# A change to a kernel

A Trainium2 kernel in raw Bass. Each change is traced through the code before it is run; then its result is given, and at the end why.

## The inputs

From the reference program:

~~~python
kernel_name = 'mk_recurrent_d1_jaxref_r8_3ea9d3'
~~~

The reference program's inputs, by name, type and shape:

~~~text
L0_attn_x: float32 [4, 512, 128]
L0_attn_Wq: float32 [8, 128, 128]
L0_attn_Wk: float32 [8, 128, 128]
L0_attn_Wv: float32 [8, 128, 128]
L0_ffn_ln_g: float32 [128]
L0_ffn_ln_b: float32 [128]
L0_ffn_w_qkv: float32 [3072, 128]
L0_ffn_w_lo: float32 [128, 1024]
L0_ffn_rt_q: float32 [2, 128]
L0_ffn_rt_kv: float32 [2, 128]
L0_ffn_qnorm_g: float32 [2, 128]
L0_ffn_cnorm_g: float32 [2, 128]
L0_ffn_null_kv: float32 [2, 2, 16, 1, 64]
L0_ffn_w_q: float32 [2, 1024, 128]
L0_ffn_w_kv: float32 [2, 2048, 128]
L0_ffn_w_out: float32 [2, 128, 1024]
~~~

## The kernel

This version passes the check below. Parts that the changes do not touch are left out, as marked.

~~~python
from contextlib import ExitStack
import numpy as np
import concourse.bass as bass
from concourse import mybir
P = 128
B, N, D = 4, 512, 128
BLK = N // P
NB = B * BLK
HA = 8
DH = 64
H = 16
PAIRS = H // 2
# ... lines 13 to 16 left out
G = 2
# ... lines 18 to 30 left out
SCALE = DH**-0.5
# ... lines 32 to 41 left out
def shape_constants():
    f = np.float32
    c = {}
    c["ident"] = np.eye(P, dtype=f)
# ... lines 46 to 85 left out
CONSTS = ["ident", "causal", "cos", "sin", "window", "rmask", "rinvk", "half", "eps", "iota", "base", "own", "fold"]
def build(nc, dram, out):
    ctx = ExitStack()
    with ctx:
# ... lines 90 to 99 left out
        ident = sb("ident", [P, P])
# ... lines 101 to 105 left out
        windowf = sb("windowf", [P, BLK * P])
        windowb = sb("windowb", [P, BLK * P], BF16)
        windowx = sb("windowx", [P, BLK * P], BF16)
        rmask = sb("rmask", [P, CTX])
        rinvk = sb("rinvk", [P, 1])
        half = sb("half", [P, 3])
        eps = sb("eps", [P, 2, NITER])
        iota = sb("iota", [P, CTX])
        base = sb("base", [P, 1])
        own = sb("own", [P, H])
        fold = sb("fold", [P, NQ])
        lng = sb("lng", [P, 1])
        lnb = sb("lnb", [P, 1])
        qg = sb("qg", [P, G])
        nkv = sb("nkv", [P, 2, G, PAIRS])
        cg = sb("cg", [P, G])
        cgs = sb("cgs", [P, G])
        rtq = sb("rtq", [P, G])
        rtk = sb("rtk", [P, G])
        NK = sb("NK", [P, G, H])
        NKT = sb("NKT", [H, G, D])
        NV = sb("NV", [H, G, D])
        gscr = sb("gscr", [P, D])
        RS = sb("RS", [P, CTX])
        RU = sb("RU", [P, CTX])
        RE = sb("RE", [P, CTX])
        rsmax = sb("rsmax", [P, 1])
        rm = sb("rm", [P, 1])
        rna = sb("rna", [P, 1])
        rsum = sb("rsum", [P, 1])
        rln = sb("rln", [P, 1])
        rm8 = sb("rm8", [P, 8])
        qhalf = sb("qhalf", [P, P])
        chosen = sb("chosen", [P, KV_ROWS], mybir.dt.uint32)
        xrows = nc.dram_tensor("xrows", (B * N, D), F32, kind="Internal").ap()
        qrow_t = sb("qrow_t", [P, Q_ROWS])
        qcode = sb("qcode", [P, BLK, G * B])
        rcount = sb("rcount", [P, BLK, G * B])
        rcnt = sb("rcnt", [P, BLK, B])
        EARLY = 14848
        early = sb("early", [P, EARLY])
        STAGE = 13824
        stage = sb("stage", [P, STAGE])
        def part(region, at, shape):
            size = int(np.prod(shape))
            names = "abcdef"[:len(shape)]
            v = region[:, at:at + size]
            if len(shape) == 1:
                return v, at + size
            spec = f"p ({' '.join(names)}) -> p {' '.join(names)}"
            return v.rearrange(spec, **{n: s for n, s in zip(names, shape)}), at + size
        o = 0
        xnT, o = part(early, o, [B, N])
        xlnT, o = part(early, o, [B, N])
        wqk, o = part(early, o, [2, 2, PAIRS // 2, P])
        wv, o = part(early, o, [PAIRS, P])
        bo, o = part(early, o, [PAIRS, D])
        dead_in_b = o
        GA, o = part(early, o, [HA, D])
        wvT, o = part(early, o, [HA, D])
        after_b = o
        wqk_in, o = part(early, o, [PAIRS, 2, 2, 2, DH // 2])
        assert o <= EARLY, o
# ... lines 169 to 178 stand in the diff
        nvb, o = part(stage, o, [G, PAIRS, H])
        routed_weights = o
        cq, o = part(stage, o, [G * PAIRS, D])
        ck, o = part(stage, o, [G * PAIRS, D])
        cv, o = part(stage, o, [G * PAIRS, D])
        co, o = part(stage, o, [G * PAIRS, D])
        assert o <= STAGE, o
        stats = sb("stats", [P, NB, 6])
        mv = sb("mv", [P, NB, 2])
        var3 = sb("var3", [P, 3, NB])
        rs3 = sb("rs3", [P, 3, NB])
        tmp3 = sb("tmp3", [P, 3, NB])
        o = 0
        yT, o = part(stage, o, [2, N])
        vN, o = part(stage, o, [2, BLK, D])
        simA, o = part(stage, o, [2, 3, N])
        assert o <= before_routed, o
        end_of_a = o
        o = 0
        pB, o = part(stage, o, [2, NW, P])
        pTB, o = part(stage, o, [NW, P])
        vS, o = part(stage, o, [2, BLK, P])
        vB, o = part(stage, o, [2, BLK, P])
        assert o <= before_routed, o
        o = routed_weights
        rc, o = part(stage, o, [2, 2, N])
        rs, o = part(stage, o, [2, 2, N])
        end_of_rope = o - B * KV_SETS * D
        axB, o = part(stage, STAGE - 2 * N, [2, N])
        rot, o = part(early, 0, [2, 2, N])
        qkT, o = part(early, after_b, [2, 2, 2, N])
        assert o <= EARLY, o
        nmB = sb("nmB", [P, 2, NW])
        rsB = sb("rsB", [P, 2, NW])
        riB = sb("riB", [P, NW])
        o = 0
        qsel, o = part(early, o, [G, B, 2 * P])
        pC, o = part(early, o, [3, 4, P])
        U, o = part(early, o, [WQ, H, NQ])
        assert o <= dead_in_b - PAIRS * D, o
        OHQ, o = part(early, dead_in_b, [NB, P])
        assert o <= after_b, o
        axC, o = part(early, after_b, [H, WQ, NQ])
        pTC, o = part(early, o, [2, 4 * P])
        assert o <= EARLY, o
        o = 0
        oT, o = part(stage, o, [B, BLK, G, W])
        OHS, o = part(stage, o, [2, BLK, P])
        oN, o = part(stage, o, [2, BLK, D])
        sN, o = part(stage, o, [2, BLK, D])
        assert o <= routed_weights, o
        o = before_routed
        XT, o = part(stage, o, [2, P])
        XN, o = part(stage, o, [6, D])
        res, o = part(stage, o, [NB, D])
        XF, o = part(stage, end_of_rope, [G * B, KV_SETS, D])
        yN, o = part(stage, end_of_rope + G * B * KV_SETS * D, [2, BLK, D])
        assert o <= STAGE, o
        eN, _ = part(stage, end_of_rope + (G * B * KV_SETS - 2 * BLK) * D, [2, BLK, D])
        nsC = sb("nsC", [P, G, B, WQ + 1, 4])
        nmC = sb("nmC", [P, 3, 4])
        dnC = sb("dnC", [P, 3, 4])
# ... lines 241 to 246 left out
        ps = ctx.enter_context(nc.psum_tensor("ps", [P, 8, N], F32))
        s_x = [sem(f"s_x{b}") for b in range(B)]
        s_ident = sem("s_ident")
        s_const = sem("s_const")
# ... lines 251 to 254 left out
        s_wb = sem("s_wb")
        s_wv = sem("s_wv")
# ... lines 257 to 265 left out
        s_xh2 = sem("s_xh2")
# ... lines 267 to 269 left out
        prep_out = sem("prep_out")
        prep_in = sem("prep_in")
# ... lines 272 to 281 left out
        y_out = sem("y_out")
        y_in = sem("y_in")
# ... lines 284 to 307 left out
        ax_in = sem("ax_in")
        out_done = sem("out_done")
        loc_in = sem("loc_in")
        code_out = sem("code_out")
        qcode_in = sem("qcode_in")
        ohq_in = sem("ohq_in")
        qsel_out = sem("qsel_out")
        qsel_in = sem("qsel_in")
        oT_zero = sem("oT_zero")
        u_out = sem("u_out")
        u_act = sem("u_act")
        u_dve = sem("u_dve")
        null_out = sem("null_out")
        null_in = sem("null_in")
        s_rows = sem("s_rows")
        chosen_in = sem("chosen_in")
        gathered = [sem(f"gathered_{i}") for i in range(G * B)]
        xn_in = sem("xn_in")
        xt_out = sem("xt_out")
        xt_in = sem("xt_in")
        csim_out = sem("csim_out")
        cmax_in = sem("cmax_in")
        cexp_in = sem("cexp_in")
        cnorm_in = sem("cnorm_in")
        cpT_out = sem("cpT_out")
        cpT_in = sem("cpT_in")
        cax_out = sem("cax_out")
        cax_in = sem("cax_in")
        pn16_in = sem("pn16_in")
        pnT_out = sem("pnT_out")
        pnT_in = sem("pnT_in")
        cout_out = sem("cout_out")
        cout_in = sem("cout_in")
        ft_out = sem("ft_out")
        ft_in = sem("ft_in")
        fin_out = sem("fin_out")
        y_ready = sem("y_ready")
        ohq_scaled = sem("ohq_scaled")
        oN_half = sem("oN_half")
        rcnt_in = sem("rcnt_in")
        e_ready = sem("e_ready")
        res_in = sem("res_in")
        s_out = sem("s_out")
        N_CONST = 2 + 5 + 1
        N_LATE = len(CONSTS) - 1 - 5 + 3
        def at_least(eng, s, n):
            if not isinstance(n, int) or n > 0:
                eng.wait_ge(s, n)
        def sweep(eng, n, body):
            body(0, True, False)
            with eng.Fori(1, n - 1) as i:
                body(i, False, False)
            body(n - 1, False, True)
        def sequences(eng, body):
            body(0, 0, 0, None)
            for g in range(G):
                if g > 0:
                    body(g, 0, g * B, (g - 1, B - 1, g * B - 1))
                with eng.Fori(1, B) as b:
                    body(g, b, b + g * B, (g, b - 1, b + (g * B - 1)))
        LAST = (G - 1, B - 1, G * B - 1)
        A_STEPS = [[(m, m * P, m * P, (m + 1) * P) for m in range(BLK)],
                   [(0, 0, P, N), (2, 3 * P, 3 * P, N)],
# ... lines 371 to 376 stand in the diff
        PLACED = 2 * 2 * 16
        W2C_LATE = 8
        W2C_IN_A = 8 - W2C_LATE
        W_NULL, W_W2C = 2 * UNITS, 2 * UNITS + 1
        @block.sync
        def _(sp):
            xv = dram["x"].rearrange("b (k p) d -> p (b k) d", p=P)
            def load_x(b):
                sp.dma_start(x[:, b * BLK:(b + 1) * BLK, :], xv[:, b * BLK:(b + 1) * BLK, :]).then_inc(s_x[b], 16)
            def load_scores(half8):
                heads = slice(HA // 2 * half8, HA // 2 * (half8 + 1))
                sp.dma_start(aq[:, heads, :], dram["Wq"][heads].rearrange("h e d -> e h d")).then_inc(s_wa[half8], 16)
                sp.dma_start(ak[:, heads, :], dram["Wk"][heads].rearrange("h e d -> e h d")).then_inc(s_wa[half8], 16)
            for b in range(B):
                load_x(b)
            load_scores(0)
            load_scores(1)
            sp.dma_start(ident[:], dram["ident"]).then_inc(s_ident, 16)
            sp.dma_start(rtq[:], dram["rt_q"]).then_inc(s_rtw, 16)
            sp.dma_start(rtk[:], dram["rt_kv"]).then_inc(s_rtw, 16)
            sp.dma_start(bv, dram["bv"]).then_inc(s_wb, 16)
            sp.dma_start(wvT, dram["WvT"]).then_inc(s_wv, 16)
            sp.dma_start(lng[:], dram["ln_g"]).then_inc(s_const, 16)
            sp.dma_start(lnb[:], dram["ln_b"]).then_inc(s_const, 16)
            early_tiles = {"rmask": rmask, "causal": causal, "rinvk": rinvk, "half": half, "eps": eps}
            for name, t in early_tiles.items():
                sp.dma_start(t[:], dram[name]).then_inc(s_const, 16)
            sp.dma_start(cg[:], dram["cg"]).then_inc(s_const, 16)
            sp.dma_start(qg[:], dram["qg"]).then_inc(s_late, 16)
            sp.dma_start(nkv[:], dram["null"]).then_inc(s_late, 16)
            late_tiles = {"cos": cos, "sin": sin, "window": windowf, "iota": iota, "base": base, "own": own, "fold": fold}
            for name, t in late_tiles.items():
                sp.dma_start(t[:], dram[name]).then_inc(s_late, 16)
            sp.dma_start(bo, dram["bo"]).then_inc(s_late, 16)
            for t, name, landed in ((cq, "cq", s_wc), (ck, "ck", s_wc), (cv, "cv", s_wo), (co, "co", s_wo)):
                sp.dma_start(t, dram[name]).then_inc(landed, 16)
            sp.dma_start(wqk_in.rearrange("p a k h f d -> p a (k h f d)"), dram["wqk"]).then_inc(s_wqk, 16)
            sp.wait_ge(logits_in, 1)
            for w in range(WQ):
                sp.dma_start(RS[Q_AT + G * B * w:Q_AT + G * B * (w + 1), 0:W],
                             RU[Q_AT:Q_AT + G * B, W * w:W * (w + 1)]).then_inc(s_spread, 16)
            sp.wait_ge(s_xhat, B)
            sp.dma_start(xrows.rearrange("(c p) d -> p c d", p=P), xhat[:]).then_inc(s_rows, 16)
            def place(j, qk, a):
                sp.wait_ge(rot_in, 2 * (2 * j + qk + 1))
                for f in range(2):
                    for h in range(2):
                        at, to = W * a + DH // 2 * h, DH * h + DH // 2 * f
                        sp.dma_start(qkT[to:to + DH // 2, j % 2, qk, a, :],
                                     rot[at:at + DH // 2, qk, f, :]).then_inc(qk_placed[qk][a], 16)
            for j in range(NG):
                if j >= 2:
                    for h in range(2):
                        sp.wait_ge(sim_out[h], 4 * (j - 1))
                for qk, a in ((0, 0), (1, 0), (0, 1), (1, 1)) if j == 0 else ((0, 0), (0, 1), (1, 0), (1, 1)):
                    place(j, qk, a)
            ov = out.rearrange("b (k p) d -> p (b k) d", p=P)
            for b in range(B - 1):
                sp.wait_ge(res_in, b + 1)
                sp.dma_start(ov[:, b * BLK:(b + 1) * BLK, :], res[:, b * BLK:(b + 1) * BLK, :]).then_inc(s_out, 16)
            for hf in range(2):
                at = slice((B - 1) * BLK + 2 * hf, (B - 1) * BLK + 2 * hf + 2)
                sp.wait_ge(res_in, B + hf)
# ... lines 440 to 442 left out
        def _(pool):
# ... lines 444 to 448 left out
            pool.tensor_copy(identb[:], ident[:])
# ... lines 450 to 462 left out
            pool.wait_ge(prep_in, J_GA + 2)
# ... lines 464 to 480 left out
            for qk in range(2):
                for f in range(2):
                    to = wqk[:, qk, f].rearrange("p j (a h d) -> p (j a) h d", a=2, h=2)
                    t = pool.tensor_scalar(to, wqk_in[:, :, qk, :, f, :], (SCALE, 1.0)[qk], None, ALU.mult)
# ... lines 485 to 533 left out
                if u + 1 < NU:
                    shifted(u + 1)
                if u + 4 < NU:
                    add(u + 4)
                if u < B:
                    pick_columns(u)
                if u == B:
                    pool.wait_ge(chosen_in, 1)
                if B <= u < B + B * KV_SETS:
                    gather(0, (u - B) // KV_SETS, 1 + (u - B) % KV_SETS)
            pool.drain()
            def fetch(g, b, k):
                it = g * B + b
                at_least(pool, cax_out, (it - 1) * WQ + k + 2)
                pool.tensor_copy(XN[:, k, :], xhat[:, b * BLK, :] if k == 0 else
                                 XF[:, (1 - g) * B + b, k - 1, :]).then_inc(xn_in, 1)
            pool.wait_ge(roped, NU)
            for g in range(G):
                for b in range(B):
                    it = g * B + b
                    pool.wait_ge(gathered[it], 16 * KV_SETS)
                    for k in range(KV_SETS + 1):
                        fetch(g, b, k)
                        if 1 <= it <= B and k > 0:
                            gather(1, it - 1, k)
                    if it == 0:
                        pool.wait_ge(loc_in, B)
                        pool.memset(oT[:], 0.0).then_inc(oT_zero, 1)
                        pool.wait_ge(qsel_out, B)
                        for c in range(NB):
                            at = OHQ[:, c, :]
                            t = pool.tensor_scalar(at, at, rcnt[:, c % BLK, c // BLK:c // BLK + 1], None, ALU.mult)
                        t.then_inc(ohq_scaled, 1)
        @block.tensor
        def _(pe):
            def bank(i, n=1):
                return ps[:, i] if n == 1 else ps[:, i:i + n]
            def job(k):
                at_least(pe, prep_in, k - 3)
                return bank(4 + k % 4)
            def product(to, j, lhs, rhs):
                for k in range(4):
                    h = 8 * (j // 2) + 2 * k + j % 2
                    rows = slice(DH * (h % 2), DH * (h % 2 + 1))
                    t = pe.matmul(to[:, k * D:(k + 1) * D], lhs[rows, h // 2, :], rhs[rows, h // 2, :],
                                  start=True, stop=True)
                return t
            for j in range(2):
                pe.wait_ge(s_wa[j], 32)
                to = job(J_GA + j)
                for k in range(4):
                    t = pe.matmul(to[:, k * D:(k + 1) * D], aq[:, 4 * j + k, :], ak[:, 4 * j + k, :],
                                  start=True, stop=True)
                t.then_inc(prep_out, 1)
            pe.wait_ge(s_ident, 16)
            for b in range(B):
                to = job(J_XNT + b)
                pe.wait_ge(s_xn, b + 1)
                for k in range(BLK):
                    t = pe.transpose(to[:, k * P:(k + 1) * P], xn[:, b * BLK + k, :], ident[:])
                t.then_inc(prep_out, 1)
            pe.wait_ge(prep_in, J_XNT + B)
            pe.wait_ge(s_rt, 1)
# ... lines 597 to 617 stand in the diff
            clear_sums(0)
            def a_y(h, b, jobs=0):
                u = 4 * h + b
                pe.wait_ge(g_loaded, h + 1)
                at_least(pe, v_in, u)
                if jobs:
                    pe.wait_ge(w_in, min(jobs, W_W2C + W2C_IN_A))
                pe.matmul(bank(7), gscr[:], xnT[:, b, :], start=True, stop=True).then_inc(y_out, 1)
            def a_v(h, b):
                u = 4 * h + b
                pe.wait_ge(y_in, u + 1)
                for k in range(BLK):
                    t = pe.matmul(ps[:, 7, k * D:(k + 1) * D], xnT[:, b, k * P:(k + 1) * P],
                                  wvT[:, bass.ds(h, 1), :].rearrange("p o d -> p (o d)"), start=True, stop=True)
                t.then_inc(v_out, 1)
            def a_scores(h, b, s):
                u = 4 * h + b
                if s == 0:
                    pe.wait_ge(y_in, u + 1)
                if s == 0:
                    at_least(pe, diag_in, u)
                else:
                    at_least(pe, relu_in, 2 * u + s - 2)
                for m, at, q0, q1 in A_STEPS[s]:
                    t = pe.matmul(ps[:, 4 + s, at:at + q1 - q0], xnT[:, b, m * P:(m + 1) * P],
                                  yT[:, b % 2, q0:q1], start=True, stop=True)
                t.then_inc(sc_out, 1)
            def a_sums(h, b, s):
                u = 4 * h + b
                if s == 0:
                    pe.wait_ge(v_in, u + 1)
                    pe.wait_ge(diag_in, u + 1)
                else:
                    pe.wait_ge(relu_in, 2 * u + s)
                for m, at, q0, q1 in A_STEPS[s]:
                    t = pe.matmul(ps[:, b, q0:q1], vN[:, b % 2, m, :], simA[:, b % 2, s, at:at + q1 - q0],
                                  start=False, stop=False, skip_group_check=True)
                return t
            def weights(job, prior):
                pe.wait_ge(v_in, prior)
                at_least(pe, w_in, job)
                if job == W_NULL:
                    pe.wait_ge(s_wc, 32)
                    pe.wait_ge(s_wo, 32)
                    pe.wait_ge(s_null, 1)
                    for p in range(PAIRS):
                        for i, (null, w) in enumerate(((nkb, cq), (nkb, cq), (nvb, co), (nvb, co))):
                            g = i % G
                            t = pe.matmul(ps[NQ * i:NQ * i + H, 7, 0:P], null[:, g, p, :], w[:, g * PAIRS + p, :],
                                          start=(p == 0), stop=(p == PAIRS - 1))
                            if p == PAIRS - 1 and i < 3:
                                t.then_inc(nulls_out, 1)
                else:
                    t = product(bank(7), job - W_W2C, cv, co)
                t.then_inc(w_out, 1)
            def score_weights(job, prior):
                pe.wait_ge(v_in, prior)
                at_least(pe, w_in, job)
                if job == 0:
                    pe.wait_ge(s_wc, 32)
                for k in range(4):
                    for j, i in ((job, 7), (job + 1, 3)):
                        h = 8 * (j // 2) + 2 * k + j % 2
                        rows = slice(DH * (h % 2), DH * (h % 2 + 1))
                        t = pe.matmul(ps[:, i, k * D:(k + 1) * D], cq[rows, h // 2, :], ck[rows, h // 2, :],
                                      start=True, stop=True)
                        if k == 3:
                            t.then_inc(w_out, 1)
            def close(b):
                pe.matmul(bank(b), identb[:], zerob[:], start=False, stop=True).then_inc(pv_done, 1)
            def b_project(s):
                j, qk = divmod(s, 2)
                b, p = divmod(2 * j, PAIRS)
                if s > 0:
                    pe.wait_ge(roped, s)
# ... lines 693 to 700 stand in the diff
                    more = not (last and b == UNITS - 1)
                    at = W_W2C + 2 * b
                    jobs = (at, at + 1) if last and 2 * b < W2C_IN_A else ()
                    ready = (0, 4, 6, 8)[b] if first else 0
                    a_scores(h, b, 0)
                    if b > 0:
                        a_sums(h, b - 1, 2)
                    elif not first:
                        a_sums(h - 1, UNITS - 1, 2)
                    if last and b > 0:
                        close(b - 1)
                    if not more:
                        pe.wait_ge(s_wq, 1)
                        pe.wait_ge(sT_in, 2)
# ... lines 715 to 720 stand in the diff
                    if first and b == 1:
                        pe.wait_ge(logits_in, 1)
                    if first and b > 0:
                        clear_sums(b)
                    a_sums(h, b, 0)
                    if first:
                        if b == 0:
                            score_weights(0, prior=4 * h + b + 2)
                    elif jobs and more:
                        weights(jobs[0], prior=4 * h + b + 2)
                    elif more:
                        a_v(nh, nb)
                    a_scores(h, b, 2)
                    a_sums(h, b, 1)
                    if jobs and more:
                        weights(jobs[1], prior=4 * h + b + 2)
                    if first and b < UNITS - 1:
                        score_weights(2 * b + 2, prior=4 * h + b + 2)
                    if first and b == UNITS - 1:
                        weights(W_NULL, prior=4 * h + b + 2)
            sweep(pe, HA, head)
            b_project(1)
            a_sums(HA - 1, UNITS - 1, 2)
            close(UNITS - 1)
            def code_columns():
                pe.wait_ge(codes, 2)
                pe.wait_ge(w_in, W_NULL + 1)
                pe.transpose(ps[:, 4, 0:KV_ROWS], RE[0:KV_ROWS, 0:NKV], ident[0:KV_ROWS, 0:KV_ROWS])
                rows = slice(Q_AT, Q_AT + Q_ROWS)
                for g in range(G):
                    pe.transpose(ps[:, 5, W + g * H:W + (g + 1) * H], NKT[:, g, :], ident[0:H, 0:H])
                pe.transpose(ps[:, 5, 0:Q_ROWS], qhalf[rows, :], ident[rows, rows]).then_inc(code_out, 1)
            def b_values(u):
                b, p = divmod(u, PAIRS)
                if u == 0:
                    pe.wait_ge(sT_in, UNITS - 1)
                if u >= 2:
                    pe.wait_ge(pT_in, 2 * (u - 1))
                for k in range(BLK):
                    t = pe.matmul(ps[:, 2, k * P:(k + 1) * P], xlnT[:, b, k * P:(k + 1) * P],
                                  wv[:, p, :], start=True, stop=True)
                t.then_inc(vB_out, 1)
            def b_scores(u):
                if u > 0:
                    pe.wait_ge(exp_in, 2 * u)
                for h, odd in ((0, 0), (1, 1), (0, 1), (1, 0)):
                    rows = slice(DH * h, DH * (h + 1))
                    pe.matmul(ps[W * odd:W * (odd + 1), 4 + h, :], identb[rows, rows],
                              (windowb if odd == h else windowx)[rows, :], start=True, stop=True)
                j, a = divmod(u, 2)
                for qk in range(2):
                    pe.wait_ge(qk_placed[qk][a], PLACED * (j + 1))
                qT, flat = qkT[:, j % 2, 0, a, :], qkT[:, j % 2, 1, a, :]
                kT = flat.rearrange("p (r i t) -> p r i t", r=2, t=W)
                for i in range(BLK):
                    for h, odd in ((0, 0), (1, 1), (0, 1), (1, 0)):
                        rows = slice(DH * h, DH * (h + 1))
                        w = 2 * i + odd
                        if odd or i == 0:
                            keys = kT[rows, :, i, :]
                        else:
                            keys = flat[rows, W * i:W * (i + 4)].rearrange("p (c t) -> p c t", t=W)[:, 0:4:3, :]
# ... lines 783 to 787 left out
            def b_turn_probs(u):
# ... lines 789 to 791 left out
                for h in range(2):
                    pe.wait_ge(norm_in, 2 * u + h + 1)
                    for i in range(BLK):
                        t = pe.transpose(ps[:, 2 + h, i * P:(i + 1) * P], pB[:, u % 2, BLK * h + i, :], ident[:])
# ... lines 796 to 810 left out
            def b_out(u):
                b, p = divmod(u, PAIRS)
# ... lines 813 to 815 left out
                for k in range(BLK):
                    to = slice(k * P, (k + 1) * P)
                    t = pe.matmul(ps[:, 7, to], axB[:, u % 2, to], bo[:, p, :], start=(p == 0 and k == 0),
                                  stop=(p == PAIRS - 1), skip_group_check=True)
# ... lines 820 to 830 left out
            def late_weights(n):
                for j in (n, n + 1):
                    pe.wait_ge(w_in, W_W2C + max(j - 1, W2C_IN_A))
                    product(bank(6 + j % 2), j, cv, co).then_inc(w_out, 1)
# ... lines 835 to 867 left out
            def turn(it, k):
                at_least(pe, xt_in, it * 6 + k)
                at_least(pe, xn_in, it * 6 + k + 1)
                pe.transpose(ps[:, 4, 0:P], XN[:, k, :], ident[:]).then_inc(xt_out, 1)
# ... lines 872 to 905 left out
            def turn_probs(it, w):
                pe.wait_ge(cnorm_in, it * WQ + w + 1)
                at_least(pe, cpT_in, it * WQ + w)
                for hg in range(4):
                    t = pe.transpose(ps[:, 3, hg * P:(hg + 1) * P], pC[:, w % 3, hg, :], ident[:])
# ... lines 911 to 985 left out
            def turn_back(b, early=True, late=True):
                at_least(pe, ft_in, 3 * b)
                if early:
                    for j in range(BLK):
                        to = slice(j * P, (j + 1) * P)
                        t = pe.transpose(ps[:, 4, to], OHQ[:, b * BLK + j, :], ident[:])
                    t.then_inc(ft_out, 1)
                    for j in range(BLK):
                        to = slice(j * P, (j + 1) * P)
                        t = pe.transpose(ps[:, 7, to], sT[:, b, to], ident[:])
                    t.then_inc(ft_out, 1)
                if late:
                    for j in range(BLK):
                        to = slice(j * P, (j + 1) * P)
                        t = pe.transpose(ps[:, 6, to], oT[:, b, j].rearrange("p g s -> p (g s)"), ident[:])
                    t.then_inc(ft_out, 1)
            def spread(b):
                pe.wait_ge(ft_in, 3 * b + 3)
                at_least(pe, y_ready, b)
                for j in range(BLK):
                    t = pe.matmul(ps[:, 5, j * P:(j + 1) * P], OHS[:, b % 2, j, :], oN[:, b % 2, j, :], start=True, stop=True)
                t.then_inc(fin_out, 1)
            def last_turn(b):
                pe.wait_ge(ft_in, 3 * b + 2)
                for hf in range(2):
                    for j in range(2):
                        t = pe.transpose(ps[:, (6, 4)[hf], j * P:(j + 1) * P],
                                         oT[:, b, 2 * hf + j].rearrange("p g s -> p (g s)"), ident[:])
                    t.then_inc(ft_out, 1)
            def last_spread(b):
                pe.wait_ge(y_ready, b)
                for hf in range(2):
                    pe.wait_ge((ft_in, oN_half)[hf], (3 * b + 3, 1)[hf])
                    for j in range(2):
                        t = pe.matmul(ps[:, (5, 3)[hf], j * P:(j + 1) * P], OHS[:, b % 2, 2 * hf + j, :],
                                      oN[:, b % 2, 2 * hf + j, :], start=True, stop=True)
                    t.then_inc(fin_out, 1)
            g, _, it = LAST
            turn_probs(it, 5)
            pe.wait_ge(ohq_scaled, 1)
            turn_back(0)
            mix(it, 4)
            turn_probs(it, 6)
            spread(0)
            mix(it, 5)
            null_probs(it)
            turn_back(1)
            mix(it, 6)
            spread(1)
            turn_back(2)
            project(g, it, 0)
            spread(2)
            turn_back(3, late=False)
            project(g, it, 1)
            pe.wait_ge(cout_in, G * B)
            last_turn(3)
            last_spread(3)
        @block.scalar
        def _(act):
            act.preload_act_table_set("natural_log_exp_and_others")
            act.wait_ge(s_var, 1)
            act.activation(tmp3[:, 0, :], var3[:, 0, :], ACT.Ln)
            act.drain()
# ... lines 1049 to 1055 stand in the diff
                                   ACT.Copy).then_inc(prep_in, 1)
            def by_half(to, j):
                at = 8 * (j // 2) + j % 2
                return to[:, at:at + 7:2, :]
            evacuate(J_GA, 2, GA)
            for b in range(B):
                act.activation(xnT[:, b, :], job(J_XNT + b), ACT.Copy).then_inc(prep_in, 1)
            act.wait_ge(s_var, 2)
# ... lines 1064 to 1075 stand in the diff
                else:
                    act.wait_ge(r_u, i)
                act.activation(RE[:], rmask[:] if first else RU[:], ACT.Exp, scale=eps[:, 0, bass.ds(i, 1)],
                               accum_out=rsum[:])
                act.drain()
                act.activation(rln[:], rsum[:], ACT.Ln, scale=rinvk[:, 0:1]).then_inc(r_l, 1)
            def a_y(h, b):
                act.wait_ge(y_out, 4 * h + b + 1)
                act.activation(yT[:, b % 2, :], ps[:, 7, :], ACT.Copy).then_inc(y_in, 1)
            def a_relu(h, b, s):
                act.wait_ge(sc_out, 3 * (4 * h + b) + s + 1)
                n = (N, 2 * P)[s - 1]
                act.activation(simA[:, b % 2, s, 0:n], ps[:, 4 + s, 0:n], ACT.Relu,
                               scale=1.0 / N).then_inc(relu_in, 1)
            def weights(job, at=7):
                act.wait_ge(w_out, job + 1)
                blocks = ps[:, at, :].rearrange("p (a b) -> p a b", b=D)
                if job == W_NULL:
                    act.wait_ge(nulls_out, 3)
                    for i in range(2 * G):
                        t = act.activation((NKT, NV)[i // G][:, i % G, :], ps[NQ * i:NQ * i + H, 7, 0:P], ACT.Copy)
                else:
                    to, gain, j = (G2, qg, job) if job < W_NULL else (W2C, cg, job - W_W2C)
                    g = j * G // 8
# ... lines 1100 to 1105 stand in the diff
                    if not (last and b == UNITS - 1):
                        a_y(*((h, b + 1) if b < UNITS - 1 else (h + 1, 0)))
                    busy = jobs is not None and not (last and 2 * b >= W2C_IN_A)
                    a_relu(h, b, 1)
                    if first and b == 0:
                        weights(0)
                        weights(1, 3)
                    elif busy and not first:
                        weights(jobs + 2 * b)
                    a_relu(h, b, 2)
                    if steps:
                        descend(4 * h + b, first=(first and b == 0))
                    if first and b < UNITS - 1:
                        weights(2 * b + 2)
                        weights(2 * b + 3, 3)
                    elif busy and not first:
                        weights(jobs + 2 * b + 1)
                if jobs == 0:
                    weights(W_NULL)
            head(0, first=True, steps=True, jobs=0)
            with act.Fori(1, STEP_HEADS) as h:
                head(h, steps=True)
            with act.Fori(STEP_HEADS, HA - 1) as h:
                head(h)
            head(HA - 1, last=True, jobs=W_W2C)
            def b_exp(u, h):
                act.wait_ge(max_in, 2 * u + h + 1)
                if h == 0 and u >= 2:
                    act.wait_ge(pT_out, 2 * (u - 1))
                for i in range(BLK):
                    at = BLK * h + i
                    t = act.activation(pB[:, u % 2, at, :], ps[:, 4 + h, i * P:(i + 1) * P], ACT.Exp,
                                       bias=nmB[:, u % 2, at:at + 1], accum_out=rsB[:, u % 2, at:at + 1])
                t.then_inc(exp_in, 1)
            def b_probs(u):
                for h in range(2):
                    act.wait_ge(pT_out, 2 * u + h + 1)
                    act.activation(pTB[:, BLK * h:BLK * (h + 1)], ps[:, 2 + h].rearrange("p (i n) -> p i n", n=P),
                                   ACT.Copy).then_inc(pT_in, 1)
            def b_mixed(u):
                act.wait_ge(ax_out, 2 * (u + 1))
                if u >= 2:
                    act.wait_ge(out_done, u - 1)
                act.activation(axB[:, u % 2, :], ps[:, 6, :], ACT.Copy).then_inc(ax_in, 1)
            def b_valued(u):
                act.wait_ge(vB_out, u + 1)
                act.activation(vB[:, u % 2], ps[:, 2, :].rearrange("p (k d) -> p k d", d=P), ACT.Copy).then_inc(vB_in, 1)
            def b_local(b):
                act.wait_ge(out_done, PAIRS * (b + 1))
                if b == 0:
                    act.wait_ge(rcnt_in, 1)
                for k in range(BLK):
                    to = slice(k * P, (k + 1) * P)
                    t = act.activation(loc[:, b, to], ps[:, 7, to], ACT.Copy, scale=rcnt[:, k, b:b + 1])
                t.then_inc(loc_in, 1)
            act.preload_act_table_set("exp_and_others")
            b_valued(0)
            for j in range(W2C_IN_A, 8):
                weights(W_W2C + j, 6 + j % 2)
            for u in range(NU):
                if u > 0:
                    b_probs(u - 1)
                b_exp(u, 0)
# ... lines 1169 to 1173 left out
                if u > 1 and u % PAIRS == 1:
                    b_local(u // PAIRS - 1)
            end = NU - 1
            def turned(it, k):
                act.wait_ge(xt_out, it * 6 + k + 1)
                act.activation(XT[:, k % 2, :], ps[:, 4, 0:P], ACT.Copy).then_inc(xt_in, 1)
            def expanded(g, it, s):
                act.wait_ge(u_out, it * 8 + s + 1)
                act.activation(U[:, :, 2 * s:2 * s + 2, :].rearrange("p w h q -> p h w q"),
                               ps[:, 0, 0:2 * WQ * NQ].rearrange("p (h w q) -> p h w q", h=2, q=NQ),
                               ACT.Copy, scale=cgs[:, g:g + 1]).then_inc(u_act, 1)
            def probs(it, w):
                n, k = (W if w == 0 else P), w % 3
                act.wait_ge(cmax_in, it * WQ + w + 1)
                for hg in range(4):
                    act.activation(pC[:, k, hg, 0:n], ps[:, 5 + k, hg * P:hg * P + n], ACT.Exp,
                                   bias=nmC[:, k, hg:hg + 1], accum_out=rsC[:, k, hg:hg + 1])
                act.activation(pnC[:, 4 * w:4 * w + 4], dnC[:, k, :], ACT.Exp).then_inc(cexp_in, 1)
            def probs_turned(it, w):
# ... lines 1193 to 1195 left out
                act.activation(pTC[0:n, w % 2, :], ps[0:n, 3, :], ACT.Copy).then_inc(cpT_in, 1)
            def mixed(it, w):
                act.wait_ge(cax_out, it * WQ + w + 1)
                act.activation(axC[:, :, w, :], ps[:, 2, :].rearrange("p (h q) -> p h q", q=NQ),
                               ACT.Copy).then_inc(cax_in, 1)
            def projected(g, b, it):
                act.wait_ge(cout_out, it + 1)
                act.activation(oT[:, bass.ds(b, 1), 0, g, NQ:].rearrange("p o s -> p (o s)"), ps[:, 0, 0:NQ], ACT.Copy)
                act.activation(oT[:, bass.ds(b, 1), 1:, g, :].rearrange("p o j s -> p (o j) s"),
                               ps[:, 0, NQ:WQ * NQ].rearrange("p (j s) -> p j s", s=W),
                               ACT.Copy).then_inc(cout_in, 1)
# ... lines 1207 to 1244 left out
            def turned_back(b, parts=(0, 1, 2)):
                for i in parts:
# ... lines 1247 to 1252 left out
                    act.activation(t[:, b % 2], ps[:, k, :].rearrange("p (j n) -> p j n", j=BLK),
                                   ACT.Copy).then_inc(ft_in, 1)
# ... lines 1255 to 1279 left out
            act.activation(oN[:, 1, 0:2], ps[:, 6, 0:2 * P].rearrange("p (j n) -> p j n", j=2), ACT.Copy).then_inc(ft_in, 1)
            last_exps(3)
        @block.vector
        def _(dve):
# ... lines 1284 to 1317 left out
            for k in range(NB):
                t = dve.tensor_scalar(xh2[:, k, :], xn[:, k, :], rs3[:, 1, k:k + 1], None, ALU.mult)
                if k % BLK == BLK - 1:
                    t.then_inc(s_xh2, 1)
            dve.wait_ge(s_const, 16 * N_CONST)
# ... lines 1323 to 1402 left out
            def head(h, first=False, steps=False, late=None, last=False):
                for b in range(UNITS):
# ... lines 1405 to 1410 left out
                    if first:
# ... lines 1412 to 1419 left out
                    if steps and not (first and b == 0):
# ... lines 1421 to 1427 left out
            head(0, first=True, steps=True)
# ... lines 1429 to 1497 left out
            def expanded(g, it, s):
                dve.wait_ge(u_out, it * 8 + s + 1)
                dve.tensor_scalar(U[:, :, 2 * s:2 * s + 2, :].rearrange("p w h q -> p h w q"),
                                  ps[:, 1, 0:2 * WQ * NQ].rearrange("p (h w q) -> p h w q", h=2, q=NQ),
                                  cgs[:, g:g + 1], None, ALU.mult).then_inc(u_dve, 1)
            def null_logits():
                dve.wait_ge(null_out, 1)
                for wi in range(4):
                    for h4 in range(4):
# ... lines 1507 to 1509 left out
                        t = dve.tensor_scalar(to[:, 0:2 * G * B:pick, wi, :], got[:, 0:2 * G * B:pick, :, h4], -SCALE,
# ... lines 1511 to 1618 left out
def kernel(L0_attn_x, L0_attn_Wq, L0_attn_Wk, L0_attn_Wv, L0_ffn_ln_g, L0_ffn_ln_b, L0_ffn_w_qkv, L0_ffn_w_lo,
# ... lines 1620 to 1626 left out
    rows = lambda w: w.reshape(PAIRS, P, D).transpose(1, 0, 2)
    grouped = lambda w: w.reshape(G * PAIRS, P, D).transpose(1, 0, 2)
    kv, null = a(L0_ffn_w_kv), a(L0_ffn_null_kv)
    arrays = {
# ... lines 1631 to 1633 left out
        "wqk": qkv[:2 * inner].reshape(2, PAIRS, P, D).transpose(3, 1, 0, 2).reshape(D, PAIRS, 2 * P),
        "bv": rows(qkv[2 * inner:]), "bo": rows(a(L0_ffn_w_lo).T),
        "qg": a(L0_ffn_qnorm_g).T, "cg": a(L0_ffn_cnorm_g).T,
# ... lines 1637 to 1639 left out
        "null": null.reshape(2, G, PAIRS, P).transpose(3, 0, 1, 2),
# ... lines 1641 to 1650 left out
~~~

## The check

Each version is built for the chip and then run in the instruction-level simulator with its race detector on. The run must end, and the outputs must be finite and agree with the reference within bounds. A version can fail by a data race, a semaphore race, a deadlock, NaN or inf, wrong values, a read of memory that it has not written, or a refusal by the build. The simulator fills memory that was never written with NaN and refuses most reads of bytes that still belong to an earlier tile. The race detector takes semaphore waits and drains, with what follows from them, as order. Queue order serves between TensorE's matmuls and transposes, except in the row-tile case below; on another engine it does not order a compute instruction's write after an earlier compute instruction's read, whatever the distance. It also counts as data races, when nothing orders them, two engines on one PSUM bank and 32-partition quadrant, reads included; two matmuls from different row tiles of one tiling mode into one bank and quadrant; and two Pool instructions in which different Q7 cores both read or both write the same 16 partitions, the cores being counted from each operand's start partition. A wait on an engine's compute instruction covers its earlier compute instructions. Most reads of SBUF or PSUM bytes last written under another tensor's name are refused, padding included.

## Change 1, to the kernel above

~~~diff
--- before.py
+++ after.py
@@ -169,10 +169,10 @@
         o = 0
         xn = sT[:].rearrange("p b (k d) -> p (b k) d", d=D)
         xh2 = loc[:].rearrange("p b (k d) -> p (b k) d", d=D)
-        bv, o = part(stage, o, [PAIRS, D])
         aq, o = part(stage, o, [HA, D])
         ak, o = part(stage, o, [HA, D])
         RT, o = part(stage, o, [B, RT_ROWS])
+        bv, o = part(stage, o, [PAIRS, D])
         o = 5120
         before_routed = o
         nkb, o = part(stage, o, [G, PAIRS, H])
@@ -371,6 +371,7 @@
                    [(1, 0, 2 * P, N)]]
         block = ctx.enter_context(nc.Block())
         J_GA, J_XNT, J_WV, J_XLNT, J_END = 0, 2, 6, 8, 12
+        LATE_BANK = {J_WV: 2, J_WV + 1: 3, J_XLNT: 6, J_XLNT + 1: 5, J_XLNT + 2: 2, J_XLNT + 3: 3}
         STEP_HEADS = NITER // UNITS
         NU = B * PAIRS
         NG = NU // 2
@@ -597,21 +598,7 @@
             for b in range(B):
                 t = pe.matmul(ps[0:RT_ROWS, 1, :], RT[:, b, :], xnT[:, b, :], start=(b == 0), stop=(b == B - 1))
             t.then_inc(logits, 1)
-            pe.wait_ge(s_wb, 16)
-            for j in range(2):
-                to = job(J_WV + j)
-                for k in range(4):
-                    t = pe.transpose(to[:, k * P:(k + 1) * P], bv[:, 4 * j + k, :], ident[:])
-                t.then_inc(prep_out, 1)
-            for b in range(B):
-                to = job(J_XLNT + b)
-                pe.wait_ge(s_xh2, b + 1)
-                for k in range(BLK):
-                    t = pe.transpose(to[:, k * P:(k + 1) * P], xh2[:, b * BLK + k, :], ident[:])
-                t.then_inc(prep_out, 1)
             pe.wait_ge(g_loaded, 1)
-            pe.wait_ge(prep_in, J_END)
-            pe.wait_ge(s_wv, 16)
             pe.wait_ge(s_zero, 1)
             def clear_sums(b):
                 pe.matmul(bank(b), identb[:], zerob[:], start=True, stop=False)
@@ -693,8 +680,27 @@
                 for f in range(2):
                     t = pe.matmul(bank(f), wqk[:, qk, f, p // 2, :], xlnT[:, b, :], start=True, stop=True)
                 t.then_inc(qk_out, 1)
+            def turned_values(j):
+                to = bank(LATE_BANK[J_WV + j])
+                for k in range(4):
+                    t = pe.transpose(to[:, k * P:(k + 1) * P], bv[:, 4 * j + k, :], ident[:])
+                t.then_inc(prep_out, 1)
+            def turned_tokens(b):
+                to = bank(LATE_BANK[J_XLNT + b])
+                pe.wait_ge(s_xh2, b + 1)
+                if b >= 2:
+                    pe.wait_ge(prep_in, J_WV + b - 1)
+                for k in range(BLK):
+                    t = pe.transpose(to[:, k * P:(k + 1) * P], xh2[:, b * BLK + k, :], ident[:])
+                t.then_inc(prep_out, 1)
             a_y(0, 0)
+            pe.wait_ge(s_wb, 16)
+            turned_values(0)
+            turned_values(1)
+            pe.wait_ge(s_wv, 16)
             a_v(0, 0)
+            for b in range(B):
+                turned_tokens(b)
             def head(h, first, last):
                 for b in range(UNITS):
                     nh, nb = (h, b + 1) if b < UNITS - 1 else (h + 1, 0)
@@ -715,6 +721,8 @@
                         b_project(0)
                     if more:
                         a_y(nh, nb, ready if first else at if last and b > 0 else W_NULL + 1)
+                    if first and b == 0:
+                        pe.wait_ge(prep_in, J_END)
                     a_scores(h, b, 1)
                     if more and (jobs or first):
                         a_v(nh, nb)
@@ -1049,7 +1057,7 @@
             act.activation(rs3[:, 0, :], tmp3[:, 0, :], ACT.Exp, scale=-0.5).then_inc(s_ln, 1)
             def job(k):
                 act.wait_ge(prep_out, k + 1)
-                return ps[:, 4 + k % 4, :]
+                return ps[:, 4 + k % 4 if k < J_WV else LATE_BANK[k], :]
             def evacuate(j0, n, to):
                 for j in range(n):
                     act.activation(to[:, 4 * j:4 * j + 4, :], job(j0 + j).rearrange("p (a b) -> p a b", b=D),
@@ -1064,12 +1072,6 @@
             act.activation(tmp3[:, 1:3, :], var3[:, 1:3, :], ACT.Ln)
             act.drain()
             act.activation(rs3[:, 1:3, :], tmp3[:, 1:3, :], ACT.Exp, scale=-0.5).then_inc(s_ln, 1)
-            evacuate(J_WV, 2, wv)
-            act.wait_ge(s_const, 16 * N_CONST)
-            for b in range(B):
-                act.activation(xlnT[:, b, :], job(J_XLNT + b), ACT.Identity, bias=lnb[:, 0:1],
-                               scale=lng[:, 0:1]).then_inc(prep_in, 1)
-            act.activation(cgs[:], cg[:], ACT.Copy, scale=SCALE)
             def descend(i, first=False):
                 if first:
                     act.wait_ge(r_start, 1)
@@ -1100,6 +1102,12 @@
                     t = act.activation(by_half(to, j), blocks, ACT.Copy, scale=gain[:, g:g + 1])
                 t.then_inc(w_in, 1)
             a_y(0, 0)
+            evacuate(J_WV, 2, wv)
+            act.wait_ge(s_const, 16 * N_CONST)
+            for b in range(B):
+                act.activation(xlnT[:, b, :], job(J_XLNT + b), ACT.Identity, bias=lnb[:, 0:1],
+                               scale=lng[:, 0:1]).then_inc(prep_in, 1)
+            act.activation(cgs[:], cg[:], ACT.Copy, scale=SCALE)
             act.wait_ge(s_late, 16 * N_LATE)
             def head(h, first=False, last=False, steps=False, jobs=None):
                 for b in range(UNITS):
~~~

### Trace

1. The hunks, in order.
- Layout: `bv` moves from the front of `stage` to behind `aq`, `ak`, `RT`.
- New table `LATE_BANK`: jobs 6, 7 to banks 2, 3; jobs 8 to 11 to banks 6, 5, 2, 3.
- PE: the transposes of `bv` and `xh2` leave the preparation, with the waits on `s_wb`, `prep_in` at `J_END` and `s_wv`.
- PE: `turned_values` and `turned_tokens` are added and issued around `a_v(0, 0)`.
- PE: `pe.wait_ge(prep_in, J_END)` enters head 0, b = 0, after `a_y`.
- ACT: `job` picks the bank from the table for k >= 6.
- ACT: the evacuations into `wv` and `xlnT`, the `s_const` wait and the `cgs` copy move behind `a_y(0, 0)`.

2. Layout in elements. Each of `bv`, `aq`, `ak` takes 1024. After the change `aq` is 0–1024, `ak` 1024–2048, `RT` starts at 2048 and `bv` follows. `RT` takes 4·RT_ROWS, and `ps[0:RT_ROWS, 1, :]` bounds RT_ROWS at 128, so `bv` ends by 3584. That is below `o = 5120`, so `nkb` is untouched and the sum is the same as before. Phase A puts `yT` at 0–1024, `vN` at 1024–2048, `simA` at 2048–5120. So `yT` lies on `aq`, `vN` on `ak`, and `simA` on `RT` and `bv`. All are views of `stage`, so no bytes change tensor name.

3. Does `yT` overwrite `aq` too soon? ACT writes `yT[:, 0]` after `act.wait_ge(y_out, 1)`. That increment is on a PE matmul issued after the J_GA matmuls that read `aq`; the Trainium skill states that MATMULs start and complete in program order. The DMA of `aq` was awaited by PE through `s_wa`. Closed. `vN` over `ak` needs `v_out`, which is later still on PE.

4. Does anything overwrite `bv` before its transposes read it? The earliest writes there are `simA` for b = 0. The ACT part, `a_relu(0, 0, 1)`, comes after ACT's `evacuate(J_WV, 2, wv)`, which waits `prep_out` 7 and 8, so the transposes are finished. The s = 0 block is not written by the printed `a_relu`; its writer's line is left out. Its data comes from bank 4 under `sc_out`, incremented by `a_scores(0, 0, 0)`, issued after all the late transposes. A wait on that increment covers them. `RT` is read only by the logits matmuls, earlier still. The `bv` DMA is awaited by `pe.wait_ge(s_wb, 16)` just before its first read.

5. Bank use on PE up to head 0. J_GA used banks 4, 5; J_XNT used 6, 7, 4, 5; `pe.wait_ge(prep_in, J_XNT + B)`, that is 6, shows all six evacuated. Logits use bank 1, `clear_sums(0)` bank 0, `a_y(0, 0)` bank 7. None of these is 2, 3, 5 or 6 still in use.
- `turned_values(0)`, `(1)`: banks 2, 3, `prep_out` 7, 8.
- `a_v(0, 0)`: waits `y_in` 1, so ACT has read bank 7.
- `turned_tokens(0)`: bank 6; `(1)`: bank 5; `prep_out` 9, 10.
- `turned_tokens(2)`: bank 2, waits `prep_in` at 6 + 2 − 1 = 7, ACT's first `wv` copy.
- `turned_tokens(3)`: bank 3, waits 8, the second `wv` copy.
The reuse of banks 2 and 3 closes on `pe.wait_ge(prep_in, J_WV + b - 1)`.

6. Does ACT read the same banks? `4 + k % 4 if k < J_WV else LATE_BANK[k]` parses as a conditional over the whole sum. k = 6 gives 2, 7 gives 3, 8 to 11 give 6, 5, 2, 3. The waits are `prep_out` at k + 1, so 7 to 12, in the order PE increments. Only printed PE lines raise `prep_out`, and ACT raises `prep_in` in its own order, so no count can be met by a different increment.

7. Collisions once head 0 starts while ACT is still reading 6, 5, 2, 3? `a_scores(0, 0, 0)` writes bank 4, free since `prep_in` 6. `a_y(0, 1)` writes bank 7 after `v_in` 1. Then `pe.wait_ge(prep_in, J_END)` means all six late evacuations are complete. Only after that come `a_scores(0, 0, 1)` on bank 5, `score_weights(0)` on banks 7 and 3, and `a_scores(0, 0, 2)` on bank 6. `clear_sums` of banks 2 and 3 comes at b = 2, 3. With the bits cleared by `start=True`, the transposes leave nothing behind. Closed.

8. Deadlock between PE and ACT? PE order: y_out 1; prep_out 7, 8; wait y_in 1; v_out 1; prep_out 9, 10; wait prep_in 7; 11; wait prep_in 8; 12; bank 4 scores; wait v_in 1; y_out 2; wait prep_in 12. ACT order: wait y_out 1, y_in 1; wait 7, 8 giving prep_in 7, 8; wait `s_const`; wait 9 to 12 giving prep_in 9 to 12; wait `s_late`; then head with y_out 2. Every ACT wait on `y_out` or `prep_out` is met by a PE line that does not need a later ACT line. `s_const` and `s_late` are raised by input DMAs. In particular PE gives y_out 2 before it waits for 12, and neither of those waits on the other.

9. Do the tokens wait on a blocked DVE? `s_xh2` comes from the DVE loop before its `s_const` wait; that loop reads `rs3[:, 1, :]`, which ACT writes ahead of `a_y(0, 0)`, its increment being `s_ln`. So ACT does not delay it. `v_in` 1 comes from DVE lines left out; even if DVE waited for `prep_in` 12 first, step 8 reaches 12 without `v_in`. A hidden Pool wait for 12 before `g_loaded` or `s_zero` would block; the printed Pool wait is only `prep_in` at `J_GA + 2`. Lines there are left out and give no fault.

10. Later consumers. `wv` and `xlnT` are read by `b_values` and `b_project`, after the head 0 wait at 12 on the same engine. `b_project` follows in `last`, so RAW order holds. `xh2` shares `loc`, whose printed writer is `b_local` after `out_done` in phase B, long after the tokens are evacuated. `cgs` is read in phase C `expanded`, behind `u_out` from PE, which follows many ACT increments made after the copy. `s_wv` is awaited directly before `a_v(0, 0)`, the first reader of `wvT`.

11. Operands: the transposes are 128 by 128 fp32 from SBUF into PSUM with `ident`, as before, and none uses a smaller row tile. ACT reads PSUM and writes SBUF, legal, with Copy and Identity, fillers in every table set according to the Trainium skill.

12. Weighing. The riskiest new access is the early reuse of banks 5, 6 and 3 by head 0 against ACT's late reads; `pe.wait_ge(prep_in, J_END)` ahead of `a_scores(h, b, 1)` closes it. The `bv` overlay by `simA` closes on `prep_out` and `sc_out`. The only remainder is unprinted Pool and DVE lines. The forecast is that the version passes.

Verdict before the run: it passes the check (chance of passing: 88 in 100).

### Result

The version passed the check. It also gave the right result on a Trainium2 chip.

## Why change 1 passed

A near version failed with a data race:

~~~text
RaceCondition: Single-core race (core 0)
WRITE(stage) without proper synchronization with prior op READ(stage) which is PE instruction #31, but this WRITE is only synchronized with PE instructions through #30.
Prior Instruction I-1227 :  PE Matmult wait:S[s_wb]>=16 out=[dt.float32@ps_set+1024:[[4096, 128], [1, 128]]] in=[dt.float32@ident_set:[[128, 128], [1, 128]], dt.float32@stage_set:[[13824, 128], [1, 128]]] start_tensor_calc=True stop_tensor_calc=True is_transpose=True tile_size=(128, 128) tile_position=(0, 0) 
[cut]
~~~

From that version to this one:

~~~diff
--- before.py
+++ after.py
@@ -170,8 +170,8 @@
         xn = sT[:].rearrange("p b (k d) -> p (b k) d", d=D)
         xh2 = loc[:].rearrange("p b (k d) -> p (b k) d", d=D)
-        bv, o = part(stage, o, [PAIRS, D])
         aq, o = part(stage, o, [HA, D])
         ak, o = part(stage, o, [HA, D])
         RT, o = part(stage, o, [B, RT_ROWS])
+        bv, o = part(stage, o, [PAIRS, D])
         o = 5120
         before_routed = o
~~~

The change puts `a_y(0, 0)` ahead of the `bv` transposes on PE, so ACT may write `yT[:, 0]` as soon as `y_out` is 1, while those transposes are still to come. `yT` occupies elements 0 to 1024 of `stage`.

The near version differs only in keeping `bv` at the front, 0 to 1024, the same bytes. Its message names a read of `stage_set` with no offset by a transpose with `wait:S[s_wb]>=16`, PE #31, and a write synchronized only through #30. That read is the first transpose of `turned_values(0)`. The writer's instruction is cut, but the printed PE matmuls and transposes ahead of that read number 8 + 16 + 4 + 1 + 1 = 30 (J_GA, J_XNT, logits, `clear_sums(0)`, `a_y(0, 0)`), so #30 is the `a_y` matmul carrying `y_out`. The printed write to these bytes that waits on `y_out` is ACT's `yT` copy.

The line that keeps this version right is `bv, o = part(stage, o, [PAIRS, D])` placed after `RT`. Now `yT` lies on `aq`, whose reads precede `a_y` on PE, and `bv` lies under `simA`. ACT's printed `simA` writes follow `evacuate(J_WV, 2, wv)` and a wait on `sc_out`, which PE raises only after the transposes.

The check's description says that a wait on an engine's compute instruction covers its earlier compute instructions; that it does not cover a later one is what the message shows, with #31 against #30. The chip result was right for this version; no chip result is given for the near version.

The trace in hindsight. The forecast was right. Steps 2 to 4 decided it: "`yT` lies on `aq`", and `bv` under `simA` behind `prep_out` and `sc_out`. The recount agrees: 2048 + 4·128 + 1024 = 3584 at most, below 5120. Steps 5 to 8 also hold: jobs 2 to 5 used banks 6, 7, 4, 5, and `prep_in` at 7 and 8 guards the reuse of banks 2 and 3. 

Step 4 rested on a left-out writer for the s = 0 block of `simA`, and step 9 on left-out DVE and Pool lines. The pass in the simulator settles both doubts for the check.

To carry over. When reads are moved later on one engine past a matmul whose increment releases a write elsewhere, compare the byte range of the moved operand with every overlay that the increment lets be written; a wait on that matmul does not cover reads issued after it.
